# A change to a kernel

A Trainium2 kernel in raw Bass. Each change is traced through the code before it is run; then its result is given, and at the end why.

## The inputs

The reference program's inputs, by name, type and shape:

~~~text
x: float32 [4, 1024, 256]
ctx_2048: float32 [4, 77, 512]
mask_BxS2_ik0: int32 [4, 77]
L0_attn_Wq: float32 [256, 256]
L0_attn_bq: float32 [256]
L0_attn_Wk: float32 [256, 256]
L0_attn_bk: float32 [256]
L0_attn_Wv: float32 [256, 256]
L0_attn_bv: float32 [256]
L0_attn_Wo: float32 [256, 256]
L0_attn_bo: float32 [256]
L0_attn_ln_g: float32 [256]
L0_attn_ln_b: float32 [256]
L0_xattn_b: float32 [1]
L0_ffn_router_w: float32 [256, 8]
L0_ffn_up_w: float32 [8, 256, 1024]
L0_ffn_down_w: float32 [8, 1024, 256]
~~~

## The kernel

This version passes the check below. Parts that the changes do not touch are left out, as marked.

~~~python
from contextlib import ExitStack
import concourse.bass as bass
from concourse import mybir
F32 = mybir.dt.float32
F16 = mybir.dt.float16
BF16 = mybir.dt.bfloat16
I32 = mybir.dt.int32
ALU = mybir.AluOpType
ACT = mybir.ActivationFunctionType
AX_X = mybir.AxisListType.X
ABSMAX = bass.bass_isa.ReduceOp.absmax
P = 128
B, N, C = 4, 1024, 256
CC = C // P
TB = N // P
NT = B * TB
LH, LD = 16, 16
HPC = P // LD
XH, XD = 8, 32
XPC = P // XD
KEYS = 77
CTX = 2 * C
EXP, TOPK, HID = 8, 4, 1024
HC = HID // P
SLOTS = 256
SB = SLOTS // P
ETILES = (TOPK * B * N + EXP * (SLOTS - 1)) // SLOTS
EBLOCKS = ETILES * SB
# ... lines 29 to 31 left out
FLAT = XH * KEYS
# ... lines 33 to 35 left out
MASKED = -1e30
XSCALE = 64.0
WTARGET = 64.0
# ... lines 39 to 60 left out
def layer_kernel(nc, x, ctx, mask, Wq, bq, Wk, bk, Wv, bv, Wo, bo, ln_g, ln_b, xb, router, up, down, out):
    rows = nc.dram_tensor("token_rows", [ROWS, ROW // 2], F32, kind="Internal").ap()
    acc = nc.dram_tensor("token_sums", [ROWS, C], F32, kind="Internal").ap()
    with ExitStack() as all_:
        def keep(name, shape, dt):
            return all_.enter_context(nc.sbuf_tensor(name, shape, dt))
# ... lines 67 to 76 left out
        with ExitStack() as plan:
            def tab(name, shape, dt):
                return plan.enter_context(nc.sbuf_tensor(name, shape, dt))
            k["slot_row"] = tab("slot_row", [P, EBLOCKS], I32)
            k["tile_expert"] = tab("tile_expert", [P, ETILES], I32)
# ... lines 82 to 88 left out
def attention(nc, k, rows, acc, x, ctx, mask, Wq, bq, Wk, bk, Wv, bv, Wo, bo, ln_g, ln_b, xb, router, up, down):
    st = ExitStack()
    with st:
        def sb(name, shape, dt=F32):
            return st.enter_context(nc.sbuf_tensor(name, shape, dt))
        def ps(name, shape, dt=F32):
            return st.enter_context(nc.psum_tensor(name, shape, dt))
        def sem(name):
            return st.enter_context(nc.semaphore(name))
        ident, ones, nhalf = k["ident"], k["ones"], k["nhalf"]
        X = sb("X", [P, TB, C])
        Q = sb("Q", [P, TB, C])
        KZ = sb("KZ", [P, TB * (ROW // 2)])
        V = sb("V", [P, TB, CC, P + 1])
        K = KZ[:, 0:TB * C].rearrange("p (t c) -> p t c", c=C)
# ... lines 104 to 165 left out
        vx_loaded, mask_ready, pool_step = sem("vx_loaded"), sem("mask_ready"), sem("pool_step")
# ... lines 167 to 193 left out
        block = st.enter_context(nc.Block())
        @block.sync
        def _(sp):
# ... lines 197 to 248 left out
        def _(pool):
            steps = [0]
            def done(ins):
                steps[0] += 1
                ins.then_inc(consts, 1)
                pool.wait_ge(consts, steps[0])
            done(pool.memset(ident[:, :], 0.0))
            done(pool.affine_select(out=ident[:, :], in_=ident[:, :], compare_op=ALU.not_equal, fill=1.0,
                                    base=0, pattern=[[-1, P]], channel_multiplier=1))
# ... lines 258 to 264 left out
            for c, (h0, h1) in enumerate(SPAN):
                col = vx[:, c, 0:h1 - h0, XD]
                done(pool.memset(col, 1.0))
                done(pool.affine_select(out=col, in_=col, compare_op=ALU.is_ge, fill=0.0, base=c * P - h0 * KEYS,
                                        pattern=[[-KEYS, h1 - h0]], channel_multiplier=1))
                done(pool.affine_select(out=col, in_=col, compare_op=ALU.is_ge, fill=0.0, base=h0 * KEYS + KEYS - 1 - c * P,
                                        pattern=[[KEYS, h1 - h0]], channel_multiplier=-1))
            for tile, heads, d in ((hsel, XPC, XD), (bsel, HPC, LD)):
                done(pool.memset(tile[:, :], 1.0))
                done(pool.affine_select(out=tile[:, :], in_=tile[:, :], compare_op=ALU.is_ge, fill=0.0,
                                        base=0, pattern=[[-d, heads]], channel_multiplier=1))
                done(pool.affine_select(out=tile[:, :], in_=tile[:, :], compare_op=ALU.is_ge, fill=0.0,
                                        base=d - 1, pattern=[[d, heads]], channel_multiplier=-1))
# ... lines 278 to 280 left out
            done(pool.affine_select(out=lower[:, :, :], in_=lower[:, :, :], compare_op=ALU.is_gt, fill=0.0,
                                    base=0, pattern=[[1, EXP], [-1, EXP]], channel_multiplier=0))
# ... lines 283 to 294 left out
            with pool.Fori(0, B) as b:
# ... lines 296 to 300 left out
                for h in range(XPC):
                    ins = pool.tensor_scalar(mbf[:, h, :], mrow[:, :], MASKED, None, ALU.mult)
# ... lines 303 to 324 left out
        def _(act):
            for w in range(4):
                for o in range(CC):
                    use = w * CC + o
                    act.wait_ge(trans_ready, use + 1)
                    dst = wqkv[:, :, w * C + o * P:w * C + (o + 1) * P] if w < 3 else woT[:, :, o * P:(o + 1) * P]
# ... lines 331 to 335 left out
            def copy_probs(b, part, j):
                s = 3 * TB + CROSS[part, j]
                act.wait_ge(trans_ready, TRANS_SETUP + TRANS_BATCH * b + s + 1)
                rows_, at, n = (P, 0, 4) if part == "pa" else (FLAT - 4 * P, 4, 1)
                act.activation(pT[0:rows_, j % 2, at:at + n, :], trans[s % 2][0:rows_, 0:n, :], ACT.Copy).then_inc(trans_copied, 1)
            def split_high(b, q):
                act.wait_ge(wsc_ready, PIECES * b + (q + 1))
                wt = (k["wu"], k["wd"])[q % 2]
                dst = wt[:, bass.ds(2 * b + q // 2, 1), 0, :, :].rearrange("p e c h -> p (e c h)")
# ... lines 345 to 385 left out
        def _(dve):
# ... lines 387 to 401 left out
            def scale(b, q):
                n = PIECES * b + q
                at = k["wpow"][:, bass.ds(n, 1)]
# ... lines 405 to 413 left out
            def split_low(b, q):
                wt = (k["wu"], k["wd"])[q % 2]
                at = wt[:, bass.ds(2 * b + q // 2, 1), :, :, :].rearrange("p e s c h -> p s (e c h)")
# ... lines 417 to 428 left out
            with dve.Fori(0, B) as b:
# ... lines 430 to 493 left out
                for i in range(TB + 1):
# ... lines 495 to 500 left out
                    if i < TB:
# ... lines 502 to 504 left out
                        dve.tensor_tensor(V[:, i, :, 0:P], y[:, 0:C].rearrange("p (c d) -> p c d", c=CC),
                                          X[:, i, :].rearrange("p (c d) -> p c d", c=CC), ALU.add).then_inc(small_free, 1)
# ... lines 507 to 514 left out
                for i in range(TB + 3):
# ... lines 516 to 521 left out
                    if i < TB:
# ... lines 523 to 525 left out
                        dve.tensor_reduce(xm[:, i % 2, :], lg, AX_X, ALU.max).then_inc(xm_ready, 1)
                        dve.wait_ge(xm_ready, n + 1)
                        dve.tensor_scalar(xmb[:, i % 2, :], xm[:, i % 2, :], bcol[:, 0:1], None, ALU.add).then_inc(xmb_ready, 1)
                        dve.wait_ge(xmb_ready, n + 1)
                        dve.scalar_tensor_tensor(out=pr[:, i % 2, :, :], in0=lg, scalar=bcol[:, 0:1],
                                                 in1=xmb[:, i % 2, :].unsqueeze(2).to_broadcast([P, XH, KEYS]),
                                                 op0=ALU.add, op1=ALU.subtract).then_inc(s_ready, 1)
                    j = i - 3
                    if j >= 0:
# ... lines 535 to 537 left out
                        dve.reciprocal(xr8[:, j % 2, :].unsqueeze(2), o[:, :, XD:XD + 1]).then_inc(xr8_ready, 1)
                        dve.wait_ge(xr8_ready, n + 1)
                        dve.tensor_tensor(Q[:, j, :].rearrange("p (h d) -> p h d", h=XH), o[:, :, 0:XD],
                                          xr8[:, j % 2, :].unsqueeze(2).to_broadcast([P, XH, XD]), ALU.mult).then_inc(small_free, 1)
# ... lines 542 to 550 left out
                for i in range(TB):
                    n = TB * b + i
                    dve.wait_ge(hi_ready, n + 1)
                    dve.scalar_tensor_tensor(out=XR[:, i, C:2 * C], in0=Q[:, i, :], scalar=XSCALE, in1=XR[:, i, 0:C],
                                             op0=ALU.mult, op1=ALU.subtract).then_inc(lo_ready, 1)
# ... lines 556 to 559 left out
                lj = L[:, :, :].unsqueeze(2).to_broadcast([P, TB, EXP, EXP])
                le_ = L[:, :, :].unsqueeze(3).to_broadcast([P, TB, EXP, EXP])
                r0 = 9 * b
                dve.tensor_reduce(lm[:, :], L[:, :, :], AX_X, ALU.max).then_inc(route_step, 1)
                dve.tensor_tensor(cmpa[:, :, :, :], lj, le_, ALU.is_gt).then_inc(route_step, 1)
                dve.tensor_tensor(cmpb[:, :, :, :], lj, le_, ALU.is_equal).then_inc(route_step, 1)
                dve.wait_ge(route_step, r0 + 1)
                dve.tensor_tensor(le[:, :, :], L[:, :, :], lm[:, :].unsqueeze(2).to_broadcast([P, TB, EXP]), ALU.subtract).then_inc(le_shift, 1)
                dve.wait_ge(route_step, r0 + 3)
                dve.tensor_tensor(cmpb[:, :, :, :], cmpb[:, :, :, :], lower[:, :, :].unsqueeze(1).to_broadcast([P, TB, EXP, EXP]), ALU.mult).then_inc(route_step, 1)
                dve.wait_ge(route_step, r0 + 4)
                dve.tensor_tensor(cmpa[:, :, :, :], cmpa[:, :, :, :], cmpb[:, :, :, :], ALU.add).then_inc(route_step, 1)
                dve.wait_ge(route_step, r0 + 5)
                dve.tensor_reduce(rk[:, :, :], cmpa[:, :, :, :], AX_X, ALU.add).then_inc(route_step, 1)
# ... lines 574 to 576 left out
                dve.scalar_tensor_tensor(out=le[:, :, :], in0=rk[:, :, :], scalar=float(TOPK), in1=le[:, :, :],
                                         op0=ALU.is_lt, op1=ALU.mult).then_inc(route_step, 1)
                dve.wait_ge(route_step, r0 + 7)
                dve.tensor_reduce(gsum[:, 0, :], le[:, :, :], AX_X, ALU.add).then_inc(route_step, 1)
                dve.wait_ge(route_step, r0 + 8)
                dve.reciprocal(gsum[:, 1, :], gsum[:, 0, :]).then_inc(route_step, 1)
                dve.wait_ge(route_step, r0 + 9)
                dve.tensor_tensor(XR[:, :, 2 * C:ROW].bitcast(F32), le[:, :, :],
                                  gsum[:, 1, :].unsqueeze(2).to_broadcast([P, TB, EXP]), ALU.mult).then_inc(gates_ready, 1)
        @block.tensor
        def _(pe):
            pe.wait_ge(consts, CONST_STEPS)
            pe.wait_ge(setup_loaded, 16 * 4)
            for w in range(4):
                for o in range(CC):
# ... lines 592 to 594 left out
                    for c in range(CC):
                        ins = pe.transpose(trans[use % 2][:, c, :], w_nat[:, w, o, c * P:(c + 1) * P], ident[:, :])
                    ins.then_inc(trans_ready, 1)
            pe.wait_ge(trans_copied, TRANS_SETUP)
            pe.wait_ge(lnbb_ready, CC)
            for half in range(CC):
                for c in range(CC):
                    ins = pe.matmul(small[half][:, 0:P], kdiag[:, c, :], woT[:, c, half * P:(half + 1) * P],
                                    start=(c == 0), stop=(c == CC - 1))
                ins.then_inc(small_ready, 1)
            with pe.Fori(0, B) as b:
                def trans_stage(stage, i, src):
                    s = trans_use(stage, i)
                    pe.wait_ge(trans_copied, TRANS_SETUP + TRANS_BATCH * b + s - 1)
                    for c in range(CC):
                        ins = pe.transpose(trans[s % 2][:, c, :], src(c), ident[:, :])
                    ins.then_inc(trans_ready, 1)
# ... lines 612 to 618 left out
                for c in range(CC):
                    pe.transpose(small_slot(c)[:, 0:KEYS], ctx_sb[:, c * P:(c + 1) * P], ident[0:KEYS, 0:KEYS]).then_inc(small_ready, 1)
                pe.wait_ge(x_loaded, 16 * b + 16)
                for i in range(TB + 1):
                    if i < TB:
                        trans_stage(0, i, lambda c: X[:, i, c * P:(c + 1) * P])
                    if i >= 1:
# ... lines 626 to 631 left out
                        for c in range(CC):
                            ins = pe.matmul(big[j % 2][:, 2 * C:3 * C], xT[:, c, :], wqkv[:, c, 2 * C:3 * C], start=(c == 0), stop=(c == CC - 1))
                        ins.then_inc(qkv_ready, 1)
                pe.wait_ge(kmx_ready, TB * b + TB)
                km = small_slot(CC)
                for c in range(CC):
                    ins = pe.transpose(km[:, c * P:(c + 1) * P], kmx[:, c * P:(c + 1) * P], ident[:, :])
                ins.then_inc(small_ready, 1)
                pe.wait_ge(kdiag_ready, CC * b + CC)
                pe.matmul(small_slot(CC + 1)[:, 0:C], ones[:, :], kdiag[:, :, :].rearrange("p c t -> p (c t)"),
                          start=True, stop=True).then_inc(small_ready, 1)
                pe.wait_ge(v_ready, TB * b + TB)
                for c in range(CC):
                    dst = small_slot(CC + 2 + c)
                    for i in range(TB):
                        if c == 0 and i % 4 == 0:
                            pe.wait_ge(ke_ready, 2 * b + i // 4 + 1)
                        ins = pe.matmul(dst[:, 0:P + 1], K[:, i, c * P:(c + 1) * P], V[:, i, c, :], start=(i == 0), stop=(i == TB - 1))
                    ins.then_inc(small_ready, 1)
                for i in range(TB + 1):
# ... lines 652 to 654 left out
                    if i >= 1:
# ... lines 656 to 659 left out
                        dst = small_slot(2 * CC + 2 + j)
                        for c in range(CC):
                            ins = pe.matmul(dst[:, c * (P + HPC):(c + 1) * (P + HPC)], qT[:, c, :], state[:, c, :], start=True, stop=True)
                        ins.then_inc(small_ready, 1)
                for i in range(TB + 1):
# ... lines 665 to 667 left out
                    if i >= 1:
# ... lines 669 to 672 left out
                        dst = small_slot(2 * CC + 2 + TB + j)
                        for c in range(CC):
                            ins = pe.matmul(dst[:, 0:C], zT[:, c, :], woT[:, c, :], start=(c == 0), stop=(c == CC - 1))
                        ins.then_inc(small_ready, 1)
# ... lines 677 to 679 left out
                for i in range(TB + 4):
# ... lines 681 to 684 left out
                    if 0 <= j < TB:
                        pe.wait_ge(p_ready, TB * b + j + 1)
                        flat = pr[:, j % 2, :, :].rearrange("p h k -> p (h k)")
                        for part, chunks in (("pa", range(4)), ("pb", range(4, FCH))):
                            s = 3 * TB + CROSS[part, j]
                            pe.wait_ge(trans_copied, TRANS_SETUP + TRANS_BATCH * b + s - 1)
                            for c in chunks:
                                n = min(P, FLAT - c * P)
                                ins = pe.transpose(trans[s % 2][0:n, c % 4, :], flat[:, c * P:c * P + n], ident[:, :])
                            ins.then_inc(trans_ready, 1)
                    j = i - 1
                    if 0 <= j < TB:
                        x1T = copied(3, j)
                        if j >= 2:
                            pe.wait_ge(s_ready, TB * b + j - 1)
                        for c in range(CC):
                            dst = big[j % 2][:, LOGIT0 + c * XPC * KEYS:LOGIT0 + (c + 1) * XPC * KEYS]
                            pe.matmul(dst, x1T[:, c, :], kbd[:, c, :, :].rearrange("p h k -> p (h k)"), start=True, stop=False)
                            ins = pe.matmul(dst, one16[:, :], mbf[:, :, :].rearrange("p h k -> p (h k)"), start=False, stop=True)
                        ins.then_inc(lg_ready, 1)
                    j = i - 4
                    if 0 <= j < TB:
                        pe.wait_ge(trans_copied, TRANS_SETUP + TRANS_BATCH * b + 3 * TB + CROSS["pb", j] + 1)
                        dst = small_slot(2 * CC + 2 + 2 * TB + j)
                        for c, (h0, h1) in enumerate(SPAN):
                            n = min(P, FLAT - c * P)
                            ins = pe.matmul(dst[:, h0 * (XD + 1):h1 * (XD + 1)], pT[0:n, j % 2, c, :],
                                            vx[0:n, c, 0:h1 - h0, :].rearrange("p h d -> p (h d)"),
                                            start=(c == 0), stop=(c == FCH - 1), skip_group_check=True)
                        ins.then_inc(small_ready, 1)
                for i in range(TB + 1):
                    if i < TB:
                        pe.wait_ge(x2_ready, TB * b + i + 1)
                        trans_stage(4, i, lambda c: Q[:, i, c * P:(c + 1) * P])
                    if i >= 1:
                        j = i - 1
                        x2T = copied(4, j)
                        dst = small_slot(2 * CC + 2 + 3 * TB + j)
                        for c in range(CC):
                            ins = pe.matmul(dst[:, 0:EXP], x2T[:, c, :], rw[:, c, :], start=(c == 0), stop=(c == CC - 1))
                        ins.then_inc(small_ready, 1)
def routing(nc, k):
    st = ExitStack()
    with st:
        def sb(name, shape, dt=F32):
            return st.enter_context(nc.sbuf_tensor(name, shape, dt))
        def sem(name):
            return st.enter_context(nc.semaphore(name))
        PER = N * B // SLOTS
        HALF = NT // 2
        rank, ones, ident = k["rank"], k["ones"], k["ident"]
        chosen = sb("chosen", [P, EXP, NT])
        before = sb("before", [P, P])
        reset = sb("reset", [P, EXP, NT])
        incl = sb("incl", [P, EXP, NT])
        pos = sb("pos", [P, EXP, NT])
        picked = sb("picked", [P, NT, EXP])
        steps256 = sb("steps256", [P, PER])
        cmpt = sb("cmpt", [P, EXP, PER])
        tiles = sb("tiles", [P, EXP])
        endt = sb("endt", [P, EXP])
        start = sb("start", [P, EXP])
        posk = sb("posk", [P, TOPK, NT])
# ... lines 748 to 765 stand in the diff
        te = sb("te", [P, ETILES])
        cmpe = sb("cmpe", [P, ETILES, EXP])
        hot = sb("hot", [P, ETILES, EXP])
        eio = sb("eio", [P, EXP], I32)
        eiof = sb("eiof", [P, EXP])
# ... lines 771 to 782 stand in the diff
            def done(ins):
                n[0] += 1
                ins.then_inc(made, 1)
                pool.wait_ge(made, n[0])
# ... lines 787 to 804 stand in the diff
            def done(ins):
                n[0] += 1
# ... lines 807 to 816 stand in the diff
            flat = lambda t: t[:, :, :].rearrange("p e t -> p (e t)")
            done(dve.tensor_tensor_scan(flat(incl), flat(reset), total, 0.0, ALU.mult, ALU.add))
# ... lines 819 to 825 stand in the diff
            done(dve.tensor_scalar(start[:, :], start[:, :], float(SLOTS), None, ALU.mult))
            done(dve.tensor_tensor(pos[:, :, :], pos[:, :, :], start[:, :].unsqueeze(2).to_broadcast([P, EXP, NT]), ALU.add))
            for j in range(TOPK):
                done(dve.scalar_tensor_tensor(out=picked[:, :, :].rearrange("p t e -> p e t"), in0=rank[:, :, :], scalar=float(j),
                                              in1=pos[:, :, :], op0=ALU.is_equal, op1=ALU.mult))
                done(dve.tensor_reduce(posk[:, j, :], picked[:, :, :], AX_X, ALU.add))
            done(dve.tensor_copy(posi[:, :, :], posk[:, :, :]))
            done(dve.tensor_scalar(hii[:, :, :], posi[:, :, :], 7, None, ALU.logical_shift_right))
# ... lines 834 to 869 stand in the diff
            done(dve.scalar_tensor_tensor(out=empty[:, :], in0=token[:, :], scalar=0.0, in1=pad[:, :], op0=ALU.is_equal, op1=ALU.mult))
# ... lines 871 to 886 stand in the diff
        def sb(name, shape, dt=F32):
            return st.enter_context(nc.sbuf_tensor(name, shape, dt))
        def ps(name, shape, dt=F32):
            return st.enter_context(nc.psum_tensor(name, shape, dt))
        def sem(name):
            return st.enter_context(nc.semaphore(name))
        xg = sb("xg", [P, 2, SB, ROW // 2])
        xT = sb("xT", [P, 2, 2 * CC, SLOTS], F16)
        h = sb("h", [P, PAIRS, 2 * SLOTS])
        hh = sb("hh", [P, 2, HC, SLOTS], F16)
        hl = sb("hl", [P, 2, HC, SLOTS], F16)
        y = sb("y", [P, 2, SB, C])
        gp = sb("gp", [P, 2, SB, EXP])
        gate = sb("gate", [P, ETILES * SB])
        psx = [ps(f"psx{i}", [P, 2 * CC, SLOTS], F16) for i in range(2)]
        psu = [ps(f"psu{i}", [P, 512]) for i in range(PAIRS)]
        psy = [ps(f"psy{i}", [P, SB, C]) for i in range(2)]
        warm = sb("warm", [P, 1])
        gather_rows = sb("gather_rows", [P, 2, SB], I32)
        add_rows = sb("add_rows", [P, 2, SB], I32)
        xg_loaded = [sem(f"xg_loaded{i}") for i in range(2)]
        y_added = [sem(f"y_added{i}") for i in range(2)]
        xt_ready, xt_copied, up_ready, gelu_ready = sem("xt_ready"), sem("xt_copied"), sem("up_ready"), sem("gelu_ready")
        hh_ready, hl_ready, down_ready, y_ready = sem("hh_ready"), sem("hl_ready"), sem("down_ready"), sem("y_ready")
        gather_rows_ready, add_rows_ready = sem("gather_rows_ready"), sem("add_rows_ready")
        gp_ready, gate_ready, table_loaded = sem("gp_ready"), sem("gate_ready"), sem("warm_ready")
        passed = {e: sem(f"tiles_passed_{i}") for i, e in enumerate((nc.gpsimd, nc.scalar))}
        block = st.enter_context(nc.Block())
        def lone(eng):
            eng.sem_inc(passed[eng], 1)
        @block.gpsimd
        def _(pool):
            def slot_rows(dst, t, ready):
                at = t * SB
                src = k["slot_row"][:, bass.ds(at, SB)] if not isinstance(at, int) else k["slot_row"][:, at:at + SB]
                lone(pool)
                pool.tensor_copy(dst, src).then_inc(ready, 1)
                pool.wait_ge(ready, t + 1)
                lone(pool)
            def gather(t, par, half):
                slot_rows(gather_rows[:, par, :], t, gather_rows_ready)
                for j in range(SB):
                    pool.indirect_dma_start(xg[:, par, j, :], None, rows,
                                            bass.IndirectOffsetOnAxis(ap=gather_rows[:, par, j:j + 1], axis=0)
                                            ).then_inc(xg_loaded[par], 16)
            def add(t, par, half):
                for j in range(SB):
                    pool.indirect_dma_start(acc, bass.IndirectOffsetOnAxis(ap=add_rows[:, par, j:j + 1], axis=0),
                                            y[:, par, j, :], None, compute_op=ALU.add).then_inc(y_added[par], 16)
            def step(t, par, half, prior):
                if prior:
                    pool.wait_ge(xt_ready, t - 1)
                    pool.wait_ge(gate_ready, t - 1)
                gather(t, par, half)
            def result(t, par, half, prior):
                pool.wait_ge(y_ready, SB * (t + 1))
                slot_rows(add_rows[:, par, :], t, add_rows_ready)
                if prior:
                    pool.wait_ge(y_added[1 - par], 16 * SB * (half + par))
                lone(pool)
                add(t, par, half)
            gather(0, 0, 0)
            gather(1, 1, 0)
            step(2, 0, 1, True)
            step(3, 1, 1, True)
            result(0, 0, 0, False)
            with pool.Fori(2, ETILES // 2) as u:
                for par in range(2):
                    step(2 * u + par, par, u, True)
                    result(2 * u + par - 3, 1 - par, u - 2 + par, True)
            for t in range(ETILES - ETILES % 2, ETILES):
                step(t, t % 2, t // 2, True)
            for t in range(2 * (ETILES // 2) - 3, ETILES):
                result(t, t % 2, t // 2, True)
            pool.wait_ge(y_added[0], 16 * SB * ((ETILES + 1) // 2))
            pool.wait_ge(y_added[1], 16 * SB * (ETILES // 2))
        @block.tensor
        def _(pe):
            def row_transposes(t, par, half, prior=True):
                pe.wait_ge(xg_loaded[par], 16 * SB * (half + 1))
                if prior:
                    pe.wait_ge(xt_copied, t - 1)
                for q in range(2 * CC):
                    for j in range(SB):
                        ins = pe.transpose(psx[par][:, q, j * P:(j + 1) * P], xg[:, par, j, q * P // 2:(q + 1) * P // 2].bitcast(F16), k["ident16"][:, :])
                ins.then_inc(xt_ready, 1)
            def up_products(t, par, half, e, prior=True):
                pe.wait_ge(xt_copied, t + 1)
                w = k["wu"][:, bass.ds(e, 1), :, :, :].rearrange("p e s c h -> p (e s) c h")
                for p in range(PAIRS):
                    if prior:
                        pe.wait_ge(gelu_ready, PAIRS * (t - 1) + (p + 1))
                    for i in range(2):
                        m = (2 * p + i) * P
                        n = 0
                        for c in range(CC):
                            for ws, xs in ((0, 0), (0, 1), (1, 0)):
                                ins = pe.matmul(psu[p][:, i * SLOTS:(i + 1) * SLOTS], w[:, ws, c, m:m + P], xT[:, par, xs * CC + c, :],
                                                start=(n == 0), stop=(n == 3 * CC - 1))
                                n += 1
                    ins.then_inc(up_ready, 1)
            def down_products(t, par, half, e, prior=True):
                pe.wait_ge(hl_ready, PAIRS * (t + 1))
                w = k["wd"][:, bass.ds(e, 1), :, :, :].rearrange("p e s c d -> p (e s) c d")
                for j in range(SB):
# ... lines 992 to 994 left out
                    for c in range(HC):
                        for hs, ws in ((0, 0), (0, 1), (1, 0)):
                            ins = pe.matmul(psy[par][:, j, :], (hh, hl)[hs][:, par, c, j * P:(j + 1) * P], w[:, ws, c, :],
                                            start=(n == 0), stop=(n == 3 * HC - 1))
                            n += 1
                    ins.then_inc(down_ready, 1)
            def expert_of(t):
                at = k["tile_expert"][0:1, bass.ds(t, 1)] if not isinstance(t, int) else k["tile_expert"][0:1, t:t + 1]
                return pe.value_load(at, min_val=0, max_val=EXP - 1)
            def turn(t, par, half, more=True, prior=(True, True)):
                up_products(t, par, half, expert_of(t))
                if more:
                    row_transposes(t + 1, 1 - par, half + par)
                down_products(t - 1, 1 - par, half, expert_of(t - 1), prior[0])
# ... lines 1009 to 1014 left out
            with pe.Fori(2, (ETILES - 1) // 2) as u:
                for par in range(2):
                    turn(2 * u + par, par, u)
            last = ETILES - 1
            for t in range(2 * (last // 2), ETILES):
                turn(t, t % 2, t // 2, more=t + 1 < ETILES)
            down_products(last, last % 2, last // 2, expert_of(last))
        @block.scalar
        def _(act):
            act.activation(warm[:, :], k["nhalf"][:, 0:1], ACT.Gelu_apprx_tanh).then_inc(table_loaded, 1)
            def gelus(t, par, half, prior=True):
                sc = k["up_scale"][:, bass.ds(t, 1)] if not isinstance(t, int) else k["up_scale"][:, t:t + 1]
                for p in range(PAIRS):
                    act.wait_ge(up_ready, PAIRS * t + (p + 1))
                    if prior:
                        act.wait_ge(hl_ready, PAIRS * (t - 1) + (p + 1))
                    lone(act)
                    act.activation(h[:, p, :], psu[p][:, :], ACT.Gelu_apprx_tanh, scale=sc).then_inc(gelu_ready, 1)
            def results(t, par, half, prior=True):
                if prior:
                    act.wait_ge(y_added[par], 16 * SB * half)
                act.wait_ge(gate_ready, t + 1)
                act.wait_ge(down_ready, SB * (t + 1))
                lone(act)
                for j in range(SB):
                    g = t * SB + j
                    scale = gate[:, bass.ds(g, 1)] if not isinstance(g, int) else gate[:, g:g + 1]
                    act.activation(y[:, par, j, :], psy[par][:, j, :], ACT.Copy, scale=scale).then_inc(y_ready, 1)
            gelus(0, 0, 0, False)
            gelus(1, 1, 0)
            results(0, 0, 0, False)
            gelus(2, 0, 1)
            results(1, 1, 0, False)
            gelus(3, 1, 1)
            results(2, 0, 1)
            with act.Fori(2, ETILES // 2) as u:
                for par in range(2):
                    gelus(2 * u + par, par, u)
                    results(2 * u + par - 1, 1 - par, u - 1 + par)
            for t in range(2 * (ETILES // 2), ETILES):
                gelus(t, t % 2, t // 2)
                results(t - 1, 1 - t % 2, (t - 1) // 2)
            results(ETILES - 1, (ETILES - 1) % 2, (ETILES - 1) // 2)
        @block.vector
        def _(dve):
            def take_rows(t, par, half, prior=True):
                dve.wait_ge(xt_ready, t + 1)
                if prior:
                    dve.wait_ge(up_ready, PAIRS * (t - 1))
                dve.tensor_copy(xT[:, par, :, :], psx[par][:, :, :]).then_inc(xt_copied, 1)
                pick = k["pick"][:, bass.ds(t, 1), :] if not isinstance(t, int) else k["pick"][:, t:t + 1, :]
                dve.tensor_tensor(gp[:, par, :, :], xg[:, par, :, C:ROW // 2], pick.to_broadcast([P, SB, EXP]),
                                  ALU.mult).then_inc(gp_ready, 1)
                dve.wait_ge(gp_ready, t + 1)
                at = t * SB
                dst = gate[:, bass.ds(at, SB)] if not isinstance(at, int) else gate[:, at:at + SB]
                dve.tensor_reduce(dst, gp[:, par, :, :], AX_X, ALU.add).then_inc(gate_ready, 1)
            def halves(t, par, half, prior=True):
                sc = k["h_scale"][:, bass.ds(t, 1)] if not isinstance(t, int) else k["h_scale"][:, t:t + 1]
                if prior:
                    dve.wait_ge(down_ready, SB * (t - 1))
                for p in range(PAIRS):
                    hi = hh[:, par, 2 * p:2 * p + 2, :].rearrange("p c s -> p (c s)")
                    lo = hl[:, par, 2 * p:2 * p + 2, :].rearrange("p c s -> p (c s)")
                    dve.wait_ge(gelu_ready, PAIRS * t + (p + 1))
                    dve.tensor_scalar(hi, h[:, p, :], sc, None, ALU.mult).then_inc(hh_ready, 1)
                    dve.wait_ge(hh_ready, PAIRS * t + (p + 1))
                    dve.scalar_tensor_tensor(out=lo, in0=h[:, p, :], scalar=sc, in1=hi, op0=ALU.mult, op1=ALU.subtract).then_inc(hl_ready, 1)
            take_rows(0, 0, 0, False)
            halves(0, 0, 0, False)
            take_rows(1, 1, 0, False)
            halves(1, 1, 0, False)
            take_rows(2, 0, 1)
            with dve.Fori(1, (ETILES - 1) // 2) as u:
                for par in range(2):
                    halves(2 * u + par, par, u)
                    take_rows(2 * u + par + 1, 1 - par, u + par)
            for t in range(2 * ((ETILES - 1) // 2), ETILES):
                halves(t, t % 2, t // 2)
                if t + 1 < ETILES:
                    take_rows(t + 1, 1 - t % 2, (t + 1) // 2)
def last_norm(nc, k, acc, out):
    st = ExitStack()
    with st:
        def sem(name):
            return st.enter_context(nc.semaphore(name))
        GROUPS = B
        G = NT // GROUPS
        s = st.enter_context(nc.sbuf_tensor("sums", [P, NT, C], F32))
        stat = st.enter_context(nc.sbuf_tensor("fstat", [P, 2, 6], F32))
        mv = st.enter_context(nc.sbuf_tensor("fmv", [P, NT, 2], F32))
        var = st.enter_context(nc.sbuf_tensor("fvar", [P, NT], F32))
        rstd = st.enter_context(nc.sbuf_tensor("frstd", [P, NT], F32))
        loaded = [sem(f"loaded{g}") for g in range(GROUPS)]
        stats_ready, mv_ready, var_ready, rstd_ready, normed, stored = (
            sem("fstats_ready"), sem("fmv_ready"), sem("fvar_ready"), sem("frstd_ready"), sem("normed"), sem("stored"))
        a = acc[0:B * N, :].rearrange("(t p) c -> p t c", p=P)
        o = out.rearrange("b (t p) c -> b p t c", p=P)
        block = st.enter_context(nc.Block())
        @block.sync
        def _(sp):
            for g in range(GROUPS):
                sp.dma_start(s[:, g * G:(g + 1) * G, :], a[:, g * G:(g + 1) * G, :]).then_inc(loaded[g], 16)
            for g in range(GROUPS):
                sp.wait_ge(normed, (g + 1) * G)
                sp.dma_start(o[g], s[:, g * G:(g + 1) * G, :]).then_inc(stored, 16)
            sp.wait_ge(stored, 16 * GROUPS)
        @block.vector
        def _(dve):
            for t in range(NT + 3):
                if t < NT:
                    if t % G == 0:
                        dve.wait_ge(loaded[t // G], 16)
                    dve.bn_stats(stat[:, t % 2, :], s[:, t, :]).then_inc(stats_ready, 1)
                    dve.wait_ge(stats_ready, t + 1)
                    dve.bn_aggr(mv[:, t, :], stat[:, t % 2, :]).then_inc(mv_ready, 1)
                if t >= 3:
                    i = t - 3
                    dve.wait_ge(rstd_ready, i + 1)
                    dve.tensor_scalar(s[:, i, :], s[:, i, :], mv[:, i, 0:1], rstd[:, i:i + 1], ALU.subtract, ALU.mult).then_inc(normed, 1)
        @block.gpsimd
        def _(pool):
            for t in range(NT):
                pool.wait_ge(mv_ready, t + 1)
                pool.tensor_scalar(var[:, t:t + 1], mv[:, t, 1:2], LN_EPS, None, ALU.add).then_inc(var_ready, 1)
                pool.wait_ge(var_ready, t + 1)
                pool.tensor_tensor(rstd[:, t:t + 1], var[:, t:t + 1], k["nhalf"][:, 0:1], ALU.pow).then_inc(rstd_ready, 1)
# ... lines 1142 to 1162 left out
~~~

## The check

Each version is built for the chip and then run in the instruction-level simulator with its race detector on. The run must end, and the outputs must be finite and agree with the reference within bounds. A version can fail by a data race, a semaphore race, a deadlock, NaN or inf, wrong values, a read of memory that it has not written, or a refusal by the build. The simulator fills memory that was never written with NaN and refuses most reads of bytes that still belong to an earlier tile.

## Change 1, to the kernel above

~~~diff
--- before.py
+++ after.py
@@ -748,18 +748,18 @@
         posi = sb("posi", [P, TOPK, NT], I32)
         hii = sb("hii", [P, TOPK, NT], I32)
         loi = sb("loi", [P, TOPK, NT], I32)
-        hif = sb("hif", [P, TOPK, NT])
-        lof = sb("lof", [P, TOPK, NT])
+        hif = sb("hif", [P, TOPK, NT], F16)
+        lof = sb("lof", [P, TOPK, NT], F16)
         io = sb("io", [P, EBLOCKS], I32)
         iof = sb("iof", [P, EBLOCKS])
-        io16 = sb("io16", [P, EBLOCKS], F16)
-        vali = sb("vali", [P, HALF], I32)
-        val = sb("val", [P, HALF])
+        values = sb("values", [P, EBLOCKS, NT], F16)
+        vali = sb("vali", [P, 2, HALF], I32)
+        val = sb("val", [P, NT], F16)
         padi = sb("padi", [P, EBLOCKS], I32)
         pad = sb("pad", [P, EBLOCKS])
-        RING = 4
-        lo_hot = sb("lo_hot", [P, RING, P], F16)
-        hi_hot = sb("hi_hot", [P, RING, EBLOCKS], F16)
+        lo_is = sb("lo_is", [P, P, NT], F16)
+        lo_hot = sb("lo_hot", [P, 2, P, NT], F16)
+        hi_hot = sb("hi_hot", [P, 2, EBLOCKS, NT], F16)
         late = sb("late", [P, EBLOCKS])
         token = sb("token", [P, EBLOCKS])
         empty = sb("empty", [P, EBLOCKS])
@@ -771,12 +771,15 @@
         inv = sb("inv", [P, 2 * EXP])
         fac = sb("fac", [P, 3, EXP])
         tmp = sb("tmp", [P, ETILES, EXP])
+        sum4 = sb("sum4", [P, ETILES, EXP // 2])
+        sum2 = sb("sum2", [P, ETILES, EXP // 4])
         counts = st.enter_context(nc.psum_tensor("counts", [P, 512], F32))
         table = [st.enter_context(nc.psum_tensor(f"table{i}", [P, 512], F32)) for i in range(2)]
         made, dve_step, chosen_ready, counts_ready = sem("made"), sem("dve_step"), sem("chosen_ready"), sem("counts_ready")
-        hot_ready, table_step = sem("hot_ready"), sem("table_step")
+        is_ready, hot_ready, table_step = sem("is_ready"), sem("hot_ready"), sem("table_step")
+        values_ready, ends_ready, fac_ready, pool_step = sem("values_ready"), sem("ends_ready"), sem("fac_ready"), sem("by_tile_step")
         block = st.enter_context(nc.Block())
-        MADE = 12
+        MADE_FIRST, MADE = 6, 12
         @block.gpsimd
         def _(pool):
             n = [0]
@@ -787,18 +790,45 @@
             done(pool.memset(before[:, :], 1.0))
             done(pool.affine_select(out=before[:, :], in_=before[:, :], compare_op=ALU.is_gt, fill=0.0,
                                     base=0, pattern=[[1, P]], channel_multiplier=-1))
+            done(pool.iota(io[:, :], pattern=[[1, EBLOCKS]], base=0, channel_multiplier=0))
+            done(pool.tensor_copy(iof[:, :], io[:, :]))
             done(pool.memset(reset[:, :, :], 1.0))
             done(pool.memset(reset[:, :, 0:1], 0.0))
-            done(pool.iota(io[:, :], pattern=[[1, EBLOCKS]], base=0, channel_multiplier=0))
+            assert n[0] == MADE_FIRST
+            done(pool.iota(vali[:, :, :], pattern=[[0, 2], [P, HALF]], base=1, channel_multiplier=1))
+            done(pool.tensor_copy(val[:, :], vali[:, :, :].rearrange("p h t -> p (h t)")))
             done(pool.iota(eio[:, :], pattern=[[1, EXP]], base=0, channel_multiplier=0))
-            done(pool.iota(vali[:, :], pattern=[[P, HALF]], base=1, channel_multiplier=1))
             done(pool.iota(padi[:, :].rearrange("p (t j) -> p t j", j=SB), pattern=[[0, ETILES], [P, SB]],
                            base=B * N + 1, channel_multiplier=1))
-            done(pool.tensor_copy(iof[:, :], io[:, :]))
             done(pool.tensor_copy(eiof[:, :], eio[:, :]))
-            done(pool.tensor_copy(val[:, :], vali[:, :]))
             done(pool.tensor_copy(pad[:, :], padi[:, :]))
             assert n[0] == MADE
+            m = [0]
+            def then(ins):
+                m[0] += 1
+                ins.then_inc(pool_step, 1)
+                pool.wait_ge(pool_step, m[0])
+            def sum_experts(dst, of):
+                then(pool.tensor_tensor(sum4[:, :, :], of[:, :, 0:4], of[:, :, 4:8], ALU.add))
+                then(pool.tensor_tensor(sum2[:, :, :], sum4[:, :, 0:2], sum4[:, :, 2:4], ALU.add))
+                then(pool.tensor_tensor(dst, sum2[:, :, 0], sum2[:, :, 1], ALU.add))
+            pool.wait_ge(ends_ready, 1)
+            then(pool.tensor_tensor(cmpe[:, :, :], iof[:, 0:ETILES].unsqueeze(2).to_broadcast([P, ETILES, EXP]),
+                                    endt[:, :].unsqueeze(1).to_broadcast([P, ETILES, EXP]), ALU.is_ge))
+            sum_experts(te[:, :], cmpe)
+            then(pool.tensor_scalar(te[:, :], te[:, :], float(EXP - 1), None, ALU.min))
+            then(pool.tensor_copy(k["tile_expert"][:, :], te[:, :]))
+            then(pool.tensor_tensor(hot[:, :, :], te[:, :].unsqueeze(2).to_broadcast([P, ETILES, EXP]),
+                                    eiof[:, :].unsqueeze(1).to_broadcast([P, ETILES, EXP]), ALU.is_equal))
+            pool.wait_ge(fac_ready, 1)
+            for f, dst in ((0, k["up_scale"]), (1, k["h_scale"])):
+                then(pool.tensor_tensor(tmp[:, :, :], hot[:, :, :], fac[:, f, :].unsqueeze(1).to_broadcast([P, ETILES, EXP]), ALU.mult))
+                sum_experts(dst[:, :], tmp)
+            then(pool.tensor_tensor(k["pick"][:, :, :], hot[:, :, :], fac[:, 2, :].unsqueeze(1).to_broadcast([P, ETILES, EXP]), ALU.mult))
+        @block.scalar
+        def _(act):
+            act.wait_ge(made, MADE_FIRST)
+            act.activation(values[:, :, :], iof[:, :].unsqueeze(2).to_broadcast([P, EBLOCKS, NT]), ACT.Copy).then_inc(values_ready, 1)
         @block.vector
         def _(dve):
             n = [0]
@@ -807,10 +837,16 @@
                 ins.then_inc(dve_step, 1)
                 dve.wait_ge(dve_step, n[0])
             dve.tensor_scalar(chosen[:, :, :], rank[:, :, :], float(TOPK), None, ALU.is_lt).then_inc(chosen_ready, 1)
-            dve.wait_ge(made, MADE)
-            done(dve.tensor_copy(io16[:, :], iof[:, :]))
-            done(dve.tensor_copy(k["ident16"][:, :], ident[:, :]))
+            dve.wait_ge(made, MADE_FIRST)
+            dve.tensor_copy(k["ident16"][:, :], ident[:, :])
             done(dve.tensor_scalar(steps256[:, :], iof[:, 0:PER], float(SLOTS), None, ALU.mult))
+            done(dve.reciprocal(inv[:, :], k["wpow"][:, :]))
+            wp = k["wpow"][:, :].rearrange("p (e m) -> p e m", m=2)
+            iv = inv[:, :].rearrange("p (e m) -> p e m", m=2)
+            done(dve.tensor_scalar(fac[:, 0, :], wp[:, :, 0], 1.0 / (XSCALE * WTARGET), None, ALU.mult))
+            done(dve.tensor_scalar(fac[:, 1, :], iv[:, :, 0], WTARGET, None, ALU.mult))
+            dve.scalar_tensor_tensor(out=fac[:, 2, :], in0=wp[:, :, 0], scalar=1.0 / (WTARGET * WTARGET),
+                                     in1=wp[:, :, 1], op0=ALU.mult, op1=ALU.mult).then_inc(fac_ready, 1)
             dve.wait_ge(counts_ready, 1)
             prefix = counts[:, 0:EXP * NT]
             total = counts[:, EXP * NT:2 * EXP * NT]
@@ -819,7 +855,8 @@
             done(dve.tensor_tensor(cmpt[:, :, :], incl[:, :, NT - 1:NT].to_broadcast([P, EXP, PER]),
                                    steps256[:, :].unsqueeze(1).to_broadcast([P, EXP, PER]), ALU.is_gt))
             done(dve.tensor_reduce(tiles[:, :], cmpt[:, :, :], AX_X, ALU.add))
-            done(dve.tensor_tensor_scan(endt[:, :], ones[:, 0:EXP], tiles[:, :], 0.0, ALU.mult, ALU.add))
+            dve.tensor_tensor_scan(endt[:, :], ones[:, 0:EXP], tiles[:, :], 0.0, ALU.mult, ALU.add).then_inc(ends_ready, 1)
+            dve.wait_ge(ends_ready, 1)
             done(dve.tensor_tensor(start[:, :], endt[:, :], tiles[:, :], ALU.subtract))
             done(dve.tensor_tensor(flat(pos), flat(incl), total, ALU.subtract))
             done(dve.tensor_tensor(flat(pos), flat(pos), prefix, ALU.add))
@@ -834,36 +871,19 @@
             done(dve.tensor_scalar(loi[:, :, :], posi[:, :, :], P - 1, None, ALU.bitwise_and))
             done(dve.tensor_copy(hif[:, :, :], hii[:, :, :]))
             done(dve.tensor_copy(lof[:, :, :], loi[:, :, :]))
-            q = 0
-            for h in range(2):
-                for j in range(TOPK):
-                    for t in range(HALF):
-                        T = h * HALF + t
-                        if q >= RING:
-                            dve.wait_ge(table_step, q - RING + 1)
-                        dve.tensor_scalar(lo_hot[:, q % RING, :], io16[:, 0:P], lof[:, j, T:T + 1], None, ALU.is_equal).then_inc(hot_ready, 1)
-                        dve.tensor_scalar(hi_hot[:, q % RING, :], io16[:, :], hif[:, j, T:T + 1], val[:, t:t + 1],
-                                          ALU.is_equal, ALU.mult).then_inc(hot_ready, 1)
-                        q += 1
-            done(dve.tensor_tensor(cmpe[:, :, :], iof[:, 0:ETILES].unsqueeze(2).to_broadcast([P, ETILES, EXP]),
-                                   endt[:, :].unsqueeze(1).to_broadcast([P, ETILES, EXP]), ALU.is_ge))
-            done(dve.tensor_reduce(te[:, :], cmpe[:, :, :], AX_X, ALU.add))
-            done(dve.tensor_scalar(te[:, :], te[:, :], float(EXP - 1), None, ALU.min))
-            done(dve.tensor_copy(k["tile_expert"][:, :], te[:, :]))
-            done(dve.tensor_tensor(hot[:, :, :], te[:, :].unsqueeze(2).to_broadcast([P, ETILES, EXP]),
-                                   eiof[:, :].unsqueeze(1).to_broadcast([P, ETILES, EXP]), ALU.is_equal))
-            done(dve.reciprocal(inv[:, :], k["wpow"][:, :]))
-            wp = k["wpow"][:, :].rearrange("p (e m) -> p e m", m=2)
-            iv = inv[:, :].rearrange("p (e m) -> p e m", m=2)
-            done(dve.tensor_scalar(fac[:, 0, :], wp[:, :, 0], 1.0 / (XSCALE * WTARGET), None, ALU.mult))
-            done(dve.tensor_scalar(fac[:, 1, :], iv[:, :, 0], WTARGET, None, ALU.mult))
-            done(dve.scalar_tensor_tensor(out=fac[:, 2, :], in0=wp[:, :, 0], scalar=1.0 / (WTARGET * WTARGET),
-                                          in1=wp[:, :, 1], op0=ALU.mult, op1=ALU.mult))
-            for f, dst in ((0, k["up_scale"]), (1, k["h_scale"])):
-                done(dve.tensor_tensor(tmp[:, :, :], hot[:, :, :], fac[:, f, :].unsqueeze(1).to_broadcast([P, ETILES, EXP]), ALU.mult))
-                done(dve.tensor_reduce(dst[:, :], tmp[:, :, :], AX_X, ALU.add))
-            done(dve.tensor_tensor(k["pick"][:, :, :], hot[:, :, :], fac[:, 2, :].unsqueeze(1).to_broadcast([P, ETILES, EXP]), ALU.mult))
-            dve.wait_ge(table_step, TOPK * NT)
+            dve.wait_ge(values_ready, 1)
+            dve.wait_ge(made, MADE)
+            for j in range(TOPK):
+                if j >= 2:
+                    dve.wait_ge(table_step, j - 1)
+                dve.tensor_tensor(lo_is[:, :, :], values[:, 0:P, :], lof[:, j, :].unsqueeze(1).to_broadcast([P, P, NT]),
+                                  ALU.is_equal).then_inc(is_ready, 1)
+                dve.tensor_tensor(hi_hot[:, j % 2, :, :], values[:, :, :], hif[:, j, :].unsqueeze(1).to_broadcast([P, EBLOCKS, NT]),
+                                  ALU.is_equal).then_inc(hot_ready, 1)
+                dve.wait_ge(is_ready, j + 1)
+                dve.tensor_tensor(lo_hot[:, j % 2, :, :], lo_is[:, :, :], val[:, :].unsqueeze(1).to_broadcast([P, P, NT]),
+                                  ALU.mult).then_inc(hot_ready, 1)
+            dve.wait_ge(table_step, TOPK)
             done(dve.tensor_scalar(late[:, :], table[1][:, 0:EBLOCKS], 0.0, float(HALF * P), ALU.is_gt, ALU.mult))
             done(dve.tensor_tensor(late[:, :], table[1][:, 0:EBLOCKS], late[:, :], ALU.add))
             done(dve.tensor_tensor(token[:, :], table[0][:, 0:EBLOCKS], late[:, :], ALU.add))
@@ -871,16 +891,17 @@
             done(dve.scalar_tensor_tensor(out=k["slot_row"][:, :], in0=token[:, :], scalar=-1.0, in1=empty[:, :], op0=ALU.add, op1=ALU.add))
         @block.tensor
         def _(pe):
-            pe.wait_ge(made, MADE)
+            pe.wait_ge(made, MADE_FIRST)
             pe.wait_ge(chosen_ready, 1)
             flat = chosen[:, :, :].rearrange("p e t -> p (e t)")
             pe.matmul(counts[:, 0:EXP * NT], before[:, :], flat, start=True, stop=True)
             pe.matmul(counts[:, EXP * NT:2 * EXP * NT], ones[:, :], flat, start=True, stop=True).then_inc(counts_ready, 1)
-            for q in range(TOPK * NT):
-                half, at = divmod(q, TOPK * HALF)
-                pe.wait_ge(hot_ready, 2 * q + 2)
-                pe.matmul(table[half][:, 0:EBLOCKS], lo_hot[:, q % RING, :], hi_hot[:, q % RING, :],
-                          start=(at == 0), stop=(at == TOPK * HALF - 1)).then_inc(table_step, 1)
+            for j in range(TOPK):
+                pe.wait_ge(hot_ready, 2 * j + 2)
+                for t in range(NT):
+                    ins = pe.matmul(table[t // HALF][:, 0:EBLOCKS], lo_hot[:, j % 2, :, t], hi_hot[:, j % 2, :, t],
+                                    start=(j == 0 and t % HALF == 0), stop=(j == TOPK - 1 and t % HALF == HALF - 1))
+                ins.then_inc(table_step, 1)
 def experts(nc, k, rows, acc):
     st = ExitStack()
     with st:
~~~

### Trace

1. The diff, in order.
   - Allocations: `hif` and `lof` become F16. `io16` goes. `values` [P,142,32], `lo_is` [P,128,32], `lo_hot` [P,2,128,32] and `hi_hot` [P,2,142,32] come in, all F16. `vali` becomes [P,2,16], `val` becomes F16 [P,32], and `RING` goes.
   - New `sum4` and `sum2`; new semaphores `is_ready`, `values_ready`, `ends_ready`, `fac_ready`, `pool_step`; `MADE_FIRST` = 6.
   - Pool: constants reordered, and the per-tile expert tables (`te`, `hot`, `up_scale`, `h_scale`, `pick`) moved there from Vector.
   - Scalar: a new stream fills `values`.
   - Vector: `fac` is computed early, `ends_ready` replaces one `done`, and the 128-trip one-hot loop becomes four batched trips.
   - PE: waits on `MADE_FIRST`; four batches of 32 matmuls into `table[0]` and `table[1]`.

2. Sizes: NT = 32, HALF = 16, ETILES = 18424 // 256 = 71, EBLOCKS = 142, PER = 16. Space in bytes per partition for routing follows.
   - Five tables of 1024 give 5120; `before` 512, `steps256` 64, `cmpt` 512, the three [P,8] tables 96, `posk` 512, three I32 tables 1536, `hif`/`lof` 512, `io`/`iof` 1136. Subtotal 10000.
   - `values` 9088, `vali`/`val` 192, `padi`/`pad` 1136, `lo_is` 8192, `lo_hot` 16384, `hi_hot` 18176. Subtotal 63168.
   - `late`/`token`/`empty` 1704, `te` 284, `cmpe`/`hot` 4544, `eio`/`eiof` 64, `inv` 64, `fac` 96, `tmp` 2272, `sum4` 1136, `sum2` 568. Total 73900.

3. The held tables: `wu` as 8 experts, 2 halves, 2 chunks, 1024 columns at two bytes is 65536, and `wd` the same, 131072 together. `rank` 1024, `ident` 512, `ones` 512, `ident16` 256, `wpow` 64, `slot_row` 568, `tile_expert` 284, two scales 568, `pick` 2272 give 6060. The sum is 211032 with `nhalf` not counted. The Trainium skill's SBUF page gives about 208 KiB usable, 212992 bytes. About 1960 bytes remain for `nhalf`, alignment and anything in left-out lines 67 to 76. Those declarations are left out, so this fits on the printed lines but is a real residual risk.

4. Pool constants, counted. `before` memset 1, its select 2, `io` 3, `iof` 4, `reset` 5, `reset[:, :, 0:1]` 6. The assertion for 6 holds. `vali` 7, `val` 8, `eio` 9, `padi` 10, `eiof` 11, `pad` 12. The assertion for 12 holds. Each `done` waits for its own count, so at `made` >= 6 `before`, `iof` and `reset` have landed.

5. Who reads early? Scalar reads `iof` after `made` >= 6. PE reads `before` after 6 and `chosen` after `chosen_ready`. Vector reads `iof[:, 0:PER]` and `reset` after 6. `val` (8) is read only after `dve.wait_ge(made, MADE)`, and `pad` (12) later still. `eiof` (11) is read on Pool itself, after its own wait. No early reader is uncovered.

6. `vali` pattern `[[0, 2], [P, HALF]]`, base 1: value 1 + p + 128t, repeated in both halves, at most 1 + 127 + 1920 = 2048. F16 holds 2048 exactly. `values` reaches 141, `hif` 141, `lof` 127, all exact in F16.

7. Scalar's `activation(values, iof broadcast, ACT.Copy)`: input [P,142,32] with step 0 inside, SBUF to SBUF, 4544 elements. The result is values[p,e,t] = e. Vector waits `values_ready` >= 1 before any read. The ScalarE page places copy in every table set, so no table question arises.

8. `fac` on Vector: `inv` is awaited through `done`; `fac[:,0]` and `fac[:,1]` are awaited; `fac[:,2]` posts `fac_ready`. When Pool passes `pool.wait_ge(fac_ready, 1)`, all three rows are complete. `ident16` is written without a wait and routing never reads it. The next phase does, from another block; the boundary code is outside the change.

9. `endt`: the scan posts `ends_ready` in place of `dve_step`. Does the `done` count still agree? `n[0]` moves only in `done`, so `dve_step` stays matched. Vector itself waits `ends_ready` before `start` reads `endt`, and Pool waits the same single increment. `endt` is not rewritten.

10. The Pool chain. `cmpe` is [P,71,8], compared with `iof[:, 0:71]`. `sum_experts`: 0:4 + 4:8 into `sum4`, 0:2 + 2:4 into `sum2`, then columns 0 and 1 into [P,71]. All eight columns are counted once. Every instruction passes through `then`, which waits `pool_step` at its own count, answering the GPSIMD page's warning about cores not being ordered. Reuse of `sum4`, `sum2` and `tmp` for f = 1 comes after those waits. All operands are SBUF; no PSUM touches Pool. Integer output into `tile_expert` comes from exact small floats, clamped at 7. The factors match the removed lines: one-hot times `fac` summed has only one nonzero term, so the order of addition does not matter.

11. One-hot loop, j = 0: `lo_is` written (`is_ready` 1), `hi_hot[0]` (`hot_ready` 1), wait `is_ready` >= 1, `lo_hot[0]` (`hot_ready` 2). PE waits 2, runs 32 matmuls, posts `table_step` 1. j = 1 uses slot 1 without a PE wait, and PE waits 4. j = 2 waits `table_step` >= 1, so slot 0 is free. j = 3 waits 2; PE waits 8. The final `wait_ge(table_step, TOPK)` needs 4 and gets 4.

12. Is `lo_is` overwritten at j = 1 while `lo_hot[0]` still reads it? It has one buffer, and no wait sits between the multiply of j and the compare of j + 1. This is write after read on one Vector queue. The PSUM page has strict FIFO and the VectorE page a next op that does not start before the previous pipe empties; its stale-data warning concerns a read after a write. All reads of the multiply therefore precede the later write. The read after write on `lo_is` is closed by `dve.wait_ge(is_ready, j + 1)`.

13. May `hot_ready` reach 2j + 2 by other increments? Only Vector posts it, in FIFO order: `hi_hot`, then `lo_hot`. Count 2j + 2 is the second of trip j.

14. PE accumulation: `table[0]` starts at j = 0, t = 0 and `table[1]` at j = 0, t = 16; stops are at j = 3, t = 15 and 31. The two groups interleave but sit in separate 2 KiB banks, so neither `first_mm` clears the other. Output is 142 fp32 columns. Stationary `lo_hot[:, s, :, t]` is [128,128] with step 32, moving is [128,142] with step 32, both F16. Partitions stay in dim 0. The step of 32 is within the weight-load range given by the TensorE page. MATMULs complete in order, so the increment on the last covers the batch.

15. Values: each table cell is the sum over tokens of (lo match × val) × hi match. The factor has moved from the hi side to the lo side with the same product, one token per slot. `late` still adds 2048 for the second half. `scalar=-1.0` still makes the row number from it.

16. Deadlock: Pool needs `ends_ready` and `fac_ready`. Vector needs `made` 12, posted before Pool's first such wait, plus `counts_ready` from PE, `values_ready` from Scalar, and `table_step`. No cycle exists. `io16` has no remaining printed reader.

17. Weighing: no certain fault was found. The riskiest new access is the single-buffered `lo_is`, closed against its reader by Vector's queue order and against stale reads by `dve.wait_ge(is_ready, j + 1)`. Behind it stands the space total, roughly 2 KB below the limit with a few declarations unseen; a refusal by the build would be the first failure if that margin is gone. The forecast is a pass.

Verdict before the run: it passes the check (chance of passing: 82 in 100).

### Result

The version was refused by the build.

~~~text
AssertionError: tensor_tensor on nc.gpsimd: is_ge with in0 dt.float32, in1 dt.float32 and out dt.float32 has no Pool-engine datapath: with a floating-point out the Pool engine runs only pow, or add, subtract and mult on floating-point inputs (neuron-cc: NCC_IBIR766 "the Pool engine only supports pow/add/subtract/mult for float TensorTensor", or NCC_IXCG966 / NCC_IXCG083 when in0 is a 32- or 64-bit integer); use nc.vector.tensor_tensor
  line 1181, in kernel: layer_kernel(nc, *args)
  line 86, in layer_kernel: routing(nc, k)
  line 783, in routing: @block.gpsimd
  line 816, in _: then(pool.tensor_tensor(cmpe[:, :, :], iof[:, 0:ETILES].unsqueeze(2).to_broadcast([P, ETILES, EXP]),
~~~

## Trying a fix

The build refuses `pool.tensor_tensor(cmpe[:, :, :], ...)` at line 816: `ALU.is_ge` with float32 inputs and output. The message allows Pool only pow, add, subtract and mult for such a `tensor_tensor`. Change 1 moved this compare from Vector. It moved the `ALU.is_equal` into `hot` as well, the same slip two steps later, which the build had not reached. A repair needs both tables without a Pool `tensor_tensor` compare. Vector can make `cmpe`, because `endt` and `iof` are already awaited there. `endt` never decreases along the experts, so neighbouring columns of `cmpe` differ exactly where the one-hot stands: column 0 is 1 - c0, column e is c(e-1) - c(e), column 7 is c6, as the clamp requires. That keeps `hot` on Pool and avoids a second handshake.

~~~diff
--- before.py
+++ after.py
@@ -813,12 +813,11 @@
                 then(pool.tensor_tensor(sum2[:, :, :], sum4[:, :, 0:2], sum4[:, :, 2:4], ALU.add))
                 then(pool.tensor_tensor(dst, sum2[:, :, 0], sum2[:, :, 1], ALU.add))
-            pool.wait_ge(ends_ready, 1)
-            then(pool.tensor_tensor(cmpe[:, :, :], iof[:, 0:ETILES].unsqueeze(2).to_broadcast([P, ETILES, EXP]),
-                                    endt[:, :].unsqueeze(1).to_broadcast([P, ETILES, EXP]), ALU.is_ge))
+            pool.wait_ge(ends_ready, 2)
             sum_experts(te[:, :], cmpe)
             then(pool.tensor_scalar(te[:, :], te[:, :], float(EXP - 1), None, ALU.min))
             then(pool.tensor_copy(k["tile_expert"][:, :], te[:, :]))
-            then(pool.tensor_tensor(hot[:, :, :], te[:, :].unsqueeze(2).to_broadcast([P, ETILES, EXP]),
-                                    eiof[:, :].unsqueeze(1).to_broadcast([P, ETILES, EXP]), ALU.is_equal))
+            then(pool.memset(hot[:, :, 0:1], 1.0))
+            then(pool.tensor_copy(hot[:, :, 1:EXP], cmpe[:, :, 0:EXP - 1]))
+            then(pool.tensor_tensor(hot[:, :, 0:EXP - 1], hot[:, :, 0:EXP - 1], cmpe[:, :, 0:EXP - 1], ALU.subtract))
             pool.wait_ge(fac_ready, 1)
             for f, dst in ((0, k["up_scale"]), (1, k["h_scale"])):
@@ -858,4 +857,6 @@
             dve.tensor_tensor_scan(endt[:, :], ones[:, 0:EXP], tiles[:, :], 0.0, ALU.mult, ALU.add).then_inc(ends_ready, 1)
             dve.wait_ge(ends_ready, 1)
+            dve.tensor_tensor(cmpe[:, :, :], iof[:, 0:ETILES].unsqueeze(2).to_broadcast([P, ETILES, EXP]),
+                              endt[:, :].unsqueeze(1).to_broadcast([P, ETILES, EXP]), ALU.is_ge).then_inc(ends_ready, 1)
             done(dve.tensor_tensor(start[:, :], endt[:, :], tiles[:, :], ALU.subtract))
             done(dve.tensor_tensor(flat(pos), flat(incl), total, ALU.subtract))
~~~

Pool's remaining `tensor_tensor` calls in routing use only add, subtract and mult. Vector raises `ends_ready` to 2 after its own wait for 1, so Pool's wait for 2 covers `cmpe`. `then` counts the three `hot` steps by itself, and no buffer grows. The zeros and ones stay exact. Open risks are `ALU.min` in a Pool `tensor_scalar`, the narrow SBUF margin, and whatever else the early refusal hid. A pass is likelier than not. Chance of passing: 77 in 100.

The patched version failed with a data race.

~~~text
RaceCondition: Single-core race (core 0)
WRITE(lo_is) without proper synchronization with prior op READ(lo_is) which is DVE instruction #1043, but this WRITE is only synchronized with DVE instructions through #1041.
Prior Instruction I-2715 : DVE TensorTensor wait:S[is_ready]>=1 out=[dt.float16@lo_hot_set:[[8192, 128], [1, 4096]]] in=[dt.float16@lo_is_set:[[4096, 128], [1, 4096]], dt.float16@val_set:[[32, 128], [0, 128], [1, 32]]] op=AluOpType.mult  update:S[hot_ready]++1
Current Instruction I-2716 : DVE TensorTensor out=[dt.float16@lo_is_set:[[4096, 128], [1, 4096]]] in=[dt.float16@values_set:[[4544, 128], [1, 4096]], dt.float16@lof_set+32:[[128, 128], [0, 128], [1, 32]]] op=AluOpType.is_equal  update:S[is_ready]++1
~~~

### A second try, on top of the first

The run shows that the first fault is gone: the version builds, and another fault that it hid now shows. The message names the multiply I-2715, which reads `lo_is` and posts `hot_ready`, and the compare I-2716, which writes `lo_is` again. The read is DVE #1043, but the write is synchronized only through #1041, the earlier compare counted by `is_ready`. Change 1 gave `lo_is` one buffer and put no wait between the multiply of trip j and the compare of trip j + 1. Step 12 relied on queue order, which the detector does not accept. The write needs a wait that counts the multiply. Each trip posts `hot_ready` twice, the multiply last, so before trip j the count must be 2j. Waiting there needs no second `lo_is` of 8192 bytes.

~~~diff
--- before.py
+++ after.py
@@ -876,4 +876,6 @@
             dve.wait_ge(made, MADE)
             for j in range(TOPK):
+                if j >= 1:
+                    dve.wait_ge(hot_ready, 2 * j)
                 if j >= 2:
                     dve.wait_ge(table_step, j - 1)
~~~

Trips 1, 2 and 3 now wait for 2, 4 and 6, all posted by earlier Vector trips, so no cycle arises. Each count includes the last multiply, which orders its read of `lo_is` before the rewrite. Later `hot_ready` increments follow that wait, so PE's even counts stay sound. `lo_hot` and `hi_hot` remain guarded by `table_step`. No memory is added. Wrong values or a race in a later phase, not yet reached, remain possible. Chance of passing: 85 in 100.

The patched version passed the check.

The run confirms the two patches together; the patched version was not run on a chip. For the check, the wait cures the race by counting the last read of `lo_is`, and the batched one-hot loop keeps its single `lo_is`. Not every part of change 1 stays: the first try takes the `cmpe` compare back to Vector and makes `hot` on Pool without a compare. It gives up starting trip j + 1's compares before trip j's multiply has completed. "put no wait between" is false: `dve.wait_ge(table_step, j - 1)` stood there from trip 2, but counts only the multiply two trips back. "two steps later" should be six `then` calls. `eiof` is left unread.

## Why change 1 failed

The deciding rule comes from the message: with a floating-point output, a Pool `tensor_tensor` is limited to pow, or to add, subtract and mult on floating-point inputs. `iof`, `endt`, `te`, `eiof`, `cmpe` and `hot` are all F32. Before the change both comparisons were `dve.tensor_tensor`, which is what protected them.

The second rule comes from the race report: the detector does not take Vector's queue order for a rewrite of a buffer. Short of an explicit drain between the two, the writer must have waited for a count that covers the last reader, either its own increment or one ordered after it: `dve.wait_ge(table_step, j - 1)` covers the multiply of trip j - 2 in this way, through PE. Before the change `lo_hot` and `hi_hot` went through a ring of four slots, and Vector waited on `table_step` before it wrote a slot again. The new `lo_is` is read only by Vector, and no wait before the next trip's compare counted that read.

On a chip. The build refuses this version, so no program exists and nothing reaches a chip.

The trace in hindsight. Step 10 went wrong. It visited the very line, "`cmpe` is [P,71,8], compared with `iof[:, 0:71]`", and closed legality with "All operands are SBUF; no PSUM touches Pool". It tested memory and ordering, and assumed that an operation legal on Vector is legal on Pool. The diff showed the engine change for both comparisons. The only Pool `tensor_tensor` printed in the passing kernel uses `ALU.pow`, so no printed line vouched for a comparison there.

Step 12 went wrong too. It asked the right question about `lo_is` and answered it with queue order, and the first try's run shows that the checker objects. The VectorE page also says that a next instruction that is not held starts earlier, so "does not start before the previous pipe empties" does not by itself close the rewrite. Step 17 repeated that answer. The space total of 211032 bytes recounts correctly, and the patched version, which adds no tile, was not refused for space.

To carry over. When a change moves an instruction from Vector to Pool, check its ALU operation and its input and output dtypes against what Pool accepts for that instruction form, as well as memory and waits; here float `is_ge` and `is_equal` in `tensor_tensor` are not accepted. When a single buffer is rewritten on its reader's own engine, look for an explicit drain or for a wait that counts the last read or something ordered after it, such as a later compute instruction of that engine; for two compute instructions the check does not accept queue order in its place.
